# A change to a kernel

A Trainium2 kernel in Tile for eight cores. Each change is traced through the code before it is run; then its result is given, and at the end why.

## The inputs

From the reference program:

~~~python
kernel_name = 'mk_seq_postln_d1_jaxref_r4_91b065'
~~~

The reference program's inputs, by name, type and shape, before any split over the cores:

~~~text
L0_attn_hidden_states: bfloat16 [8, 1024, 256]
L0_attn_Wq: bfloat16 [256, 256]
L0_attn_bq: bfloat16 [256]
L0_attn_Wk: bfloat16 [256, 256]
L0_attn_bk: bfloat16 [256]
L0_attn_Wv: bfloat16 [256, 256]
L0_attn_bv: bfloat16 [256]
L0_attn_Wo: bfloat16 [256, 256]
L0_attn_bo: bfloat16 [256]
L0_ffn_ln1_g: bfloat16 [256]
L0_ffn_ln1_b: bfloat16 [256]
L0_ffn_w1: bfloat16 [1024, 256]
L0_ffn_b1: bfloat16 [1024]
L0_ffn_ln2_g: bfloat16 [1024]
L0_ffn_ln2_b: bfloat16 [1024]
L0_ffn_w2: bfloat16 [256, 1024]
L0_ffn_b2: bfloat16 [256]
~~~

## The kernel

This version passes the check below. Lines that stand in the diff are not repeated here, as marked.

~~~python
from contextlib import ExitStack
import concourse.bass as bass
from concourse import mybir
from concourse.libnrt import (
    PhysicalAddress,
    get_dma_mask_from_physical,
    logical_to_physical_core_id,
)
ACT = mybir.ActivationFunctionType
ALU = mybir.AluOpType
AX = mybir.AxisListType
ENG = mybir.EngineType
BF16 = mybir.dt.bfloat16
F32 = mybir.dt.float32
EPS = 1e-5
CORES = ("core_a", "core_b", "hbm")
def input_shard_spec():
    return {
        "L0_attn_hidden_states": (CORES, None, None),
        "L0_ffn_w1": (CORES, None),
        "L0_ffn_w2": (None, CORES),
        "L0_ffn_ln2_g": (CORES,),
        "L0_ffn_ln2_b": (CORES,),
    }
def kernel(tc, ins, outs):
    nc = tc.nc
    out = outs[0]
    x = ins["L0_attn_hidden_states"]
    PE, DVE, SC, GP = nc.tensor, nc.vector, nc.scalar, nc.gpsimd
    with ExitStack() as ctx:
        cst = ctx.enter_context(tc.tile_pool(name="cst", bufs=1))
        wrk = ctx.enter_context(tc.tile_pool(name="wrk", bufs=3))
        ps_mm = ctx.enter_context(tc.tile_pool(name="psmm", bufs=8, space=bass.MemoryType.PSUM))
        def T(shape, dt, name):
            return cst.tile(shape, dt, name=name)
        def mm():
            return ps_mm.tile([128, 512], F32, name="mmps", tag="mm")
# ... lines 38 to 50 stand in the diff
        cc = ctx.enter_context(
            tc.collective(replica_groups=[list(range(8))], shared_outs=shared, sems=4 + NCH))
        sem_sc, sem_t1, sem_t2, sem_p4 = cc.sems[0:4]
        sem_o = cc.sems[4:]
        def peer(arm, r):
            base = arm.logical - arm.logical % 8
            phys = logical_to_physical_core_id(base + r, arm.node_id_4)
            return PhysicalAddress.from_phys(phys, node_id=arm.node_id_4), phys
        def push(arm, dst, src, sem, r):
            pa, phys = peer(arm, r)
            mask = get_dma_mask_from_physical(arm.pa.phys, phys)
            cc.remote_dma(dst, src, remote_sem=sem, pid=pa.pnc, routing_id=pa.rid, dma_engine_mask=mask)
            return bin(mask).count("1")
        def push_all(arm, dst, src, sem):
            near, far = [], []
            cross = 0
            for d in range(8):
                pa, phys = peer(arm, d)
                mask = get_dma_mask_from_physical(arm.pa.phys, phys)
                one = bass.Dst(dst, rid=pa.rid, pnc=pa.pnc, write_sem=sem.sem)
                if mask == 0xFFFF:
                    near.append(one)
                else:
                    far.append(one)
                    cross |= mask
            assert len(near) == 4 and len(far) == 4 and bin(cross).count("1") == 8
            cc.remote_dma_fused([
                bass.RemoteDMATransfer(dma_engine_mask=0xFFFF & ~cross, src=bass.Src(src), dsts=near),
                bass.RemoteDMATransfer(dma_engine_mask=cross, src=bass.Src(src), dsts=far),
            ])
        x_sb = T([128, 8, 256], BF16, "x_sb")
        xv = x[0, :, :].rearrange("(p t) d -> p t d", t=8)
        wn = {nm: T([128, 2, 256], BF16, nm + "_n") for nm in ("Wk", "Wv", "Wq", "Wo")}
# ... lines 84 to 132 stand in the diff
                         pattern=[[-16, 8]], channel_multiplier=1)
        GP.affine_select(out=hm8[:], in_=hm8[:], compare_op=ALU.is_ge, fill=0.0, base=15,
                         pattern=[[16, 8]], channel_multiplier=-1)
        dsel = T([128, 1152], BF16, "dsel")
        GP.memset(dsel[:], 0.0)
# ... lines 138 to 144 stand in the diff
        def w_transpose(nm, dst, ev):
            tp = tpt()
            for dc in range(2):
                for c in range(2):
                    PE.transpose(tp[:, dc, c * 128:(c + 1) * 128], wn[nm][:, c, dc * 128:(dc + 1) * 128], ident[:])
            ev(dst[:], tp[:, :, 0:256])
        def x_transpose(pr, ev):
            tp = tpt()
            for tt in range(2):
                for dc in range(2):
# ... lines 155 to 161 stand in the diff
            for tt in range(2):
                t = pr * 2 + tt
# ... lines 164 to 192 stand in the diff
            qps[n, g] = pq
# ... lines 194 to 318 stand in the diff
            for c in range(4):
                for g in range(2):
                    o = c * 256 + g * 128
                    PE.matmul(dn[:, 0:128], dsel[:, o:o + 128], q_sb[:, g, (n * 4 + c) * 128:(n * 4 + c + 1) * 128],
                              start=(k == 0), stop=(k == 7))
                    k += 1
            return dn
        def den_act(dn):
            ln = wrk.tile([128, 128], F32, name="lnz")
            z = wrk.tile([128, 128], BF16, name="zz")
            SC.activation(ln[:], dn[:, 0:128], ACT.Ln, bias=eps6[:])
            SC.activation(z[:], ln[:], ACT.Exp, scale=-1.0)
            return z
        def normq(n, z):
            for g in range(2):
                zb = mm()
                for c in range(4):
                    PE.matmul(zb[:, c * 128:(c + 1) * 128], emv[:, c, g, :], z[:], start=True, stop=True)
                ns = slice(n * 512, (n + 1) * 512)
                DVE.tensor_tensor(out=qn[:, g, ns], in0=q_sb[:, g, ns], in1=zb[:], op=ALU.mult)
        pkv = mm()
        for g in range(2):
# ... lines 341 to 380 stand in the diff
        t2raw = T([128, 256], BF16, "t2raw")
        p4s = T([128, 4], F32, "p4s")
# ... lines 383 to 502 stand in the diff
        sz = T([128, 8], F32, "sz")
        rf = T([128, 8], F32, "rf")
        def ffn1(n, j):
            ns = slice(n * 512, (n + 1) * 512)
            pf = mm()
# ... lines 508 to 531 stand in the diff
            DVE.scalar_tensor_tensor(out=zbuf[t][:], in0=p[:, 0:256], scalar=rs[:, c], in1=xc[:, t, :],
                                     op0=ALU.mult, op1=ALU.add)
        def tail_sq(t):
            c = slice(t, t + 1)
            jk = wrk.tile([128, 256], F32, name="jk2")
            DVE.tensor_tensor_reduce(out=jk[:], in0=zbuf[t][:], in1=zbuf[t][:], scale=1.0 / 256.0, scalar=EPS,
                                     op0=ALU.mult, op1=ALU.add, accum_out=sz[:, c])
# ... lines 539 to 545 stand in the diff
            ts = slice(t0, t0 + n)
# ... lines 547 to 604 stand in the diff
        tail(8)
        tail(9)
~~~

## The check

Each version is built for the chip and then run in the instruction-level simulator with its race detector on. The run must end, and the outputs must be finite and agree with the reference within bounds. A version can fail by a data race, a semaphore race, a deadlock, NaN or inf, wrong values, a read of memory that it has not written, or a refusal by the build. The simulator fills memory that was never written with NaN and refuses most reads of bytes that still belong to an earlier tile. Tile gives a tile its slot at its first write; tiles of one tag take their slots in the order in which the code first writes them, while other ready work may be reordered; a deadlock over slots is found when the kernel is built. The race detector takes semaphore waits and drains, with what follows from them, as order. Queue order serves between TensorE's matmuls and transposes, except in the row-tile case below; on another engine it does not order a compute instruction's write after an earlier compute instruction's read, whatever the distance. It also counts as data races, when nothing orders them, two engines on one PSUM bank and 32-partition quadrant, reads included; two matmuls from different row tiles of one tiling mode into one bank and quadrant; and two Pool instructions in which different Q7 cores both read or both write the same 16 partitions, the cores being counted from each operand's start partition. A wait on an engine's compute instruction covers its earlier compute instructions. Most reads of SBUF or PSUM bytes last written under another tensor's name are refused, padding included.

## Change 1, to the kernel above

~~~diff
--- before.py
+++ after.py
@@ -38,13 +38,13 @@
         def tpt():
             return ps_mm.tile([128, 2, 512], BF16, name="tpps", tag="mm")
         po_t = mm
-        CHUNKS = [(0, 2), (2, 2), (4, 2), (6, 1), (7, 1)]
+        CHUNKS = [(0, 1), (1, 1), (2, 1), (3, 1), (4, 1), (5, 1), (6, 1), (7, 1)]
         NCH = len(CHUNKS)
         recv = [T([128, 8, n * 256], BF16, "recv%d" % k) for k, (_, n) in enumerate(CHUNKS)]
         sc_all = T([128, 8, 2], F32, "sc_all")
         t1_all = T([128, 8, 2, 128], BF16, "t1_all")
         t2c = T([128, 8, 258], BF16, "t2c")
-        DVE.memset(t2c[:, :, 256:257], 1.0 / 1024.0)
+        DVE.memset(t2c[:, :, 256:258], 1.0 / 1024.0)
         p4_all = T([128, 8, 4], F32, "p4_all")
         shared = [sc_all[:], t1_all[:], t2c[:], p4_all[:]] + [r[:] for r in recv]
         ctx.enter_context(tc.manual_schedule())
@@ -84,49 +84,53 @@
         wsh = T([128, 512], BF16, "wsh")
         def wload(eng, nm):
             eng.dma_start(wn[nm][:], ins["L0_attn_" + nm][:, :].rearrange("(c p) d -> p c d", p=128))
+        bpad = T([128, 512], BF16, "bpad")
+        DVE.memset(bpad[:], 0.0)
+        DVE.memset(bpad[32:33, :], 1.0)
         wload(nc.scalar, "Wk")
-        bkpad = T([128, 256], BF16, "bkpad")
-        DVE.memset(bkpad[:], 0.0)
         nc.sync.dma_start(x_sb[:, 0:2, :], xv[:, 0:2, :])
-        nc.sync.dma_start(bkpad[0:1, :], ins["L0_attn_bk"][:].unsqueeze(0))
+        nc.sync.dma_start(wsh[:, 0:256], ins["L0_ffn_w1"][:, :])
         nc.scalar.dma_start(wsh[:, 256:512].rearrange("p (c h) -> p c h", c=2),
                             ins["L0_ffn_w2"][:, :].rearrange("(c p) h -> p c h", p=128))
         nc.sync.dma_start(x_sb[:, 2:4, :], xv[:, 2:4, :])
-        nc.sync.dma_start(wsh[:, 0:256], ins["L0_ffn_w1"][:, :])
+        nc.scalar.dma_start(bpad[0:1, 0:256], ins["L0_attn_bk"][:].unsqueeze(0))
         nc.sync.dma_start(x_sb[:, 4:6, :], xv[:, 4:6, :])
         nc.sync.dma_start(x_sb[:, 6:8, :], xv[:, 6:8, :])
         wload(nc.sync, "Wq")
+        nc.sync.dma_start(bpad[0:1, 256:512], ins["L0_attn_bq"][:].unsqueeze(0))
         wload(nc.sync, "Wv")
         wload(nc.sync, "Wo")
         SC.preload_act_table_set("natural_log_exp_and_others")
-        ident_f = T([128, 128], F32, "ident_f")
+        vrows = T([128, 128], BF16, "vrows")
+        DVE.memset(vrows[:], 0.0)
         warm = T([128, 128], BF16, "warm")
         DVE.memset(warm[:], 0.0)
-        vrows = T([128, 128], BF16, "vrows")
-        DVE.memset(vrows[:], 0.0)
-        ones = T([128, 128], BF16, "ones")
+        ones = T([128, 512], BF16, "ones")
         DVE.memset(ones[:], 1.0)
         ones_f = T([128, 128], F32, "ones_f")
         DVE.memset(ones_f[:], 1.0)
+        o128 = T([128, 128], BF16, "o128")
+        DVE.memset(o128[:], 1.0 / 128.0)
         eps6 = T([128, 1], F32, "eps6")
         DVE.memset(eps6[:], 1e-6)
+        neg1 = T([128, 1], F32, "neg1")
+        DVE.memset(neg1[:], -1.0)
+        eps2 = T([128, 1], F32, "eps2")
+        DVE.memset(eps2[:], EPS * EPS)
+        inv1024 = T([128, 1], BF16, "inv1024")
+        DVE.memset(inv1024[:], 1.0 / 1024.0)
         ident = T([128, 128], BF16, "ident")
         GP.memset(ident[:], 0.0)
         GP.affine_select(out=ident[:], in_=ident[:], compare_op=ALU.not_equal, fill=1.0, base=0,
                          pattern=[[-1, 128]], channel_multiplier=1)
-        vrowb = T([128, 128], BF16, "vrowb")
-        DVE.memset(vrowb[:], 0.0)
         off = {}
-        def rows(dst, eng, lst):
-            r0 = 0
-            for nm, n in lst:
-                eng.dma_start(dst[r0:r0 + n, :], ins[nm][:].rearrange("(c p) -> c p", p=128))
-                off[nm] = r0
-                r0 += n
-        rows(vrows, GP, [("L0_attn_bq", 2), ("L0_attn_bv", 2), ("L0_ffn_ln2_g", 1), ("L0_ffn_ln2_b", 1)])
-        bo_b = T([128, 256], BF16, "bo_b")
-        nc.sync.dma_start(bo_b[:], ins["L0_attn_bo"][:].partition_broadcast(128))
-        rows(vrowb, nc.sync, [("L0_ffn_ln1_g", 2), ("L0_ffn_ln1_b", 2), ("L0_ffn_b1", 8), ("L0_ffn_b2", 2)])
+        r0 = 0
+        for nm, n in [("L0_attn_bv", 2), ("L0_attn_bo", 2), ("L0_ffn_ln2_g", 1), ("L0_ffn_ln2_b", 1),
+                      ("L0_ffn_ln1_g", 2), ("L0_ffn_ln1_b", 2), ("L0_ffn_b1", 8), ("L0_ffn_b2", 2)]:
+            nc.sync.dma_start(vrows[r0:r0 + n, :], ins[nm][:].rearrange("(c p) -> c p", p=128))
+            off[nm] = r0
+            r0 += n
+        NV = r0
         hm8 = T([128, 8], BF16, "hm8")
         GP.memset(hm8[:], 1.0)
         GP.affine_select(out=hm8[:], in_=hm8[:], compare_op=ALU.is_ge, fill=0.0, base=0,
@@ -138,7 +142,7 @@
         wkT = T([128, 2, 256], BF16, "wkT")
         wvT = T([128, 2, 256], BF16, "wvT")
         wqT = T([128, 2, 256], BF16, "wqT")
-        woT = T([128, 2, 256], BF16, "woT")
+        woC = T([128, 2, 256], BF16, "woC")
         xT = T([128, 2, 1024], BF16, "xT")
         k_sb = T([128, 8, 256], BF16, "k_sb")
         q_sb = T([128, 2, 1024], BF16, "q_sb")
@@ -155,7 +159,7 @@
                     PE.transpose(tp[:, dc, tt * 128:(tt + 1) * 128],
                                  x_sb[:, pr * 2 + tt, dc * 128:(dc + 1) * 128], ident[:])
             ev(xT[:, :, pr * 256:(pr + 1) * 256], tp[:, :, 0:256])
-        kps = {}
+        kps, fe = {}, {}
         def k_proj(pr):
             pk = mm()
             kps[pr] = pk
@@ -164,29 +168,25 @@
                 sl = slice(t * 128, (t + 1) * 128)
                 o = pk[:, tt * 256:(tt + 1) * 256]
                 PE.matmul(o, xT[:, 0, sl], wkT[:, 0, :], start=True, stop=False)
-                PE.matmul(o, ones[:], bkpad[:], start=False, stop=False)
-                PE.matmul(o, xT[:, 1, sl], wkT[:, 1, :], start=False, stop=True)
-        fr, fe = {}, {}
-        def k_relu(pr):
-            fr[pr] = wrk.tile([128, 512], F32, name="rk")
-            SC.activation(fr[pr][:], kps[pr][:], ACT.Relu, scale=-1.0)
+                PE.matmul(o, xT[:, 1, sl], wkT[:, 1, :], start=False, stop=False)
+                PE.matmul(o, ones[:, 0:128], bpad[:, 0:256], start=False, stop=True)
         def k_exp(pr):
             fe[pr] = wrk.tile([128, 512], BF16, name="ek")
-            SC.activation(fe[pr][:], fr[pr][:], ACT.Exp, scale=-1.0)
+            SC.activation(fe[pr][:], kps[pr][:], ACT.Exp, bias=neg1[:])
         def k_max(pr):
-            DVE.scalar_tensor_tensor(out=k_sb[:, pr * 2:pr * 2 + 2, :].rearrange("p t d -> p (t d)"), in0=kps[pr][:],
-                                     scalar=1.0, in1=fe[pr][:], op0=ALU.add, op1=ALU.max)
-        hps = po_t()
-        ksps = po_t()
+            DVE.scalar_tensor_tensor(out=k_sb[:, pr * 2:pr * 2 + 2, :].rearrange("p t d -> p (t d)"), in0=fe[pr][:],
+                                     scalar=1.0, in1=kps[pr][:], op0=ALU.min, op1=ALU.max)
+        hps = mm()
+        ksps = mm()
         def h_acc(pr):
             for tt in range(2):
                 t = pr * 2 + tt
+                for g in range(2):
+                    PE.matmul(ksps[:, g:g + 1], k_sb[:, t, g * 128:(g + 1) * 128], ones[:, 0:1],
+                              start=(t == 0 and g == 0), stop=(t == 7), skip_group_check=True)
                 for c in range(2):
                     PE.matmul(hps[:, c * 256:(c + 1) * 256], x_sb[:, t, c * 128:(c + 1) * 128], k_sb[:, t, :],
                               start=(t == 0 and c == 0), stop=(t == 7), skip_group_check=True)
-                for g in range(2):
-                    PE.matmul(ksps[:, g:g + 1], k_sb[:, t, g * 128:(g + 1) * 128], ones[:, 0:1],
-                              start=(t == 0 and g == 0), stop=(t == 7), skip_group_check=True)
         qps = {}
         def q_proj(n, g):
             pq = mm()
@@ -194,125 +194,124 @@
             ns = slice(n * 512, (n + 1) * 512)
             gs = slice(g * 128, (g + 1) * 128)
             for dc in range(2):
-                PE.matmul(pq[:], wqT[:, dc, gs], xT[:, dc, ns], start=(dc == 0), stop=(dc == 1))
-        def q_relu(n, g):
-            fr[n, g] = wrk.tile([128, 512], F32, name="rq")
-            SC.activation(fr[n, g][:], qps[n, g][:], ACT.Relu, scale=-1.0, bias=nbq[:, g:g + 1])
+                PE.matmul(pq[:], wqT[:, dc, gs], xT[:, dc, ns], start=(dc == 0), stop=False)
+            PE.matmul(pq[:], bpad[:, 256 + g * 128:256 + (g + 1) * 128], ones[:], start=False, stop=True)
         def q_exp(n, g):
             fe[n, g] = wrk.tile([128, 512], BF16, name="eq")
-            SC.activation(fe[n, g][:], fr[n, g][:], ACT.Exp, scale=-1.0)
+            SC.activation(fe[n, g][:], qps[n, g][:], ACT.Exp, bias=neg1[:])
         def q_max(n, g):
-            DVE.scalar_tensor_tensor(out=q_sb[:, g, n * 512:(n + 1) * 512], in0=qps[n, g][:], scalar=bq1[:, g:g + 1],
-                                     in1=fe[n, g][:], op0=ALU.add, op1=ALU.max)
+            DVE.scalar_tensor_tensor(out=q_sb[:, g, n * 512:(n + 1) * 512], in0=fe[n, g][:], scalar=1.0,
+                                     in1=qps[n, g][:], op0=ALU.min, op1=ALU.max)
         wps = mm()
         for _ in range(24):
             PE.matmul(wps[:, 0:128], warm[:], warm[:], start=True, stop=True)
         absum = T([128, 2], F32, "absum")
         junk = T([128, 256], BF16, "junk")
         sc_send = T([128, 2], F32, "sc_send")
-        absum = T([128, 2], F32, "absum")
-        junk = T([128, 256], BF16, "junk")
-        sc_send = T([128, 2], F32, "sc_send")
-        DVE.tensor_copy(ident_f[:], ident[:])
         w_transpose("Wk", wkT, DVE.tensor_copy)
         x_transpose(0, DVE.tensor_copy)
-        x_transpose(1, DVE.tensor_copy)
         for i in range(2):
             SC.activation(junk[:], wsh[:, i * 256:(i + 1) * 256], ACT.Abs, accum_out=absum[:, i:i + 1])
+        x_transpose(1, DVE.tensor_copy)
         k_proj(0)
         pa = mm()
         PE.matmul(pa[:, 0:2], ones_f[:], absum[:], start=True, stop=True)
-        x_transpose(2, DVE.tensor_copy)
         DVE.tensor_copy(sc_send[:], pa[:, 0:2])
         for arm in tc.SwitchCoreId([ENG.Pool], n=256):
             push_all(arm, sc_all[:, arm.logical % 8, :], sc_send[:], sem_sc)
-        hm = T([128, 8, 16], BF16, "hm")
-        GP.tensor_copy(hm[:], hm8[:].unsqueeze(2).to_broadcast([128, 8, 16]))
-        hmf = hm[:].rearrange("p a b -> p (a b)")
+        x_transpose(2, DVE.tensor_copy)
+        k_proj(1)
+        x_transpose(3, DVE.tensor_copy)
+        k_exp(0)
+        k_proj(2)
+        k_exp(1)
+        k_max(0)
+        k_proj(3)
+        k_exp(2)
+        k_max(1)
+        k_exp(3)
         cmat = T([128, 2, 256], BF16, "cmat")
         GP.memset(cmat[:], -1.0 / 256.0)
         for c in range(2):
             GP.affine_select(out=cmat[:, c, :], in_=cmat[:, c, :], compare_op=ALU.not_equal,
                              fill=1.0 - 1.0 / 256.0, base=c * 128, pattern=[[-1, 256]], channel_multiplier=1)
+        hm = T([128, 8, 16], BF16, "hm")
+        GP.tensor_copy(hm[:], hm8[:].unsqueeze(2).to_broadcast([128, 8, 16]))
+        hmf = hm[:].rearrange("p a b -> p (a b)")
         emat = T([128, 4, 16, 16], BF16, "emat")
         GP.tensor_copy(emat[:], ident[:].rearrange("p (c r) -> p c r", r=32)[:, :, 0:16].unsqueeze(3)
                        .to_broadcast([128, 4, 16, 16]))
         emv = emat[:].rearrange("p c (g b) i -> p c g (b i)", g=2)
         nhalf = T([128, 8], F32, "nhalf")
         GP.memset(nhalf[:], -0.5)
-        xbo = T([128, 8, 256], F32, "xbo")
-        def x_bo(ts):
-            for t in ts:
-                GP.tensor_tensor(out=xbo[:, t, :], in0=x_sb[:, t, :], in1=bo_b[:], op=ALU.add)
-        x_bo(range(8))
-        k_relu(0)
-        k_proj(1)
-        k_relu(1)
-        k_exp(0)
-        x_transpose(3, DVE.tensor_copy)
-        k_proj(2)
-        k_max(0)
-        k_relu(2)
-        k_exp(1)
         w_transpose("Wq", wqT, DVE.tensor_copy)
-        k_proj(3)
-        k_max(1)
-        cols = T([128, 8], F32, "cols")
-        colb = T([128, 16], F32, "colb")
+        h_acc(0)
+        k_max(2)
+        q_proj(0, 0)
+        q_exp(0, 0)
+        h_acc(1)
+        k_max(3)
+        cols = T([128, 32], F32, "cols")
+        bocol = T([128, 2], BF16, "bocol")
+        lnb = T([128, 1], BF16, "lnb")
         def col(nm, i=0, n=1):
-            tl = cols if nm in ("L0_attn_bq", "L0_attn_bv", "L0_ffn_ln2_g", "L0_ffn_ln2_b") else colb
-            return tl[:, off[nm] + i:off[nm] + i + n]
-        def columns(dst, src, n):
-            tpv = tpt()
-            PE.transpose(tpv[:, 0, 0:128], src[:], ident[:])
-            DVE.tensor_copy(dst[:], tpv[:, 0, 0:n])
-        columns(cols, vrows, 8)
-        nbq = T([128, 2], F32, "nbq")
-        bq1 = T([128, 2], F32, "bq1")
-        DVE.tensor_scalar(nbq[:], col("L0_attn_bq", 0, 2), -1.0, None, ALU.mult)
-        DVE.tensor_scalar(bq1[:], col("L0_attn_bq", 0, 2), 1.0, None, ALU.add)
-        k_relu(3)
-        k_exp(2)
-        k_exp(3)
-        h_acc(0)
-        q_proj(0, 0)
+            return cols[:, off[nm] + i:off[nm] + i + n]
         q_proj(0, 1)
-        h_acc(1)
+        q_exp(0, 1)
+        h_acc(2)
+        w_transpose("Wv", wvT, SC.copy)
+        tpv = tpt()
+        PE.transpose(tpv[:, 0, 0:128], vrows[:], ident[:])
+        DVE.tensor_copy(cols[:], tpv[:, 0, 0:32])
+        h_acc(3)
+        q_proj(1, 0)
+        pwo = mm()
+        for dc in range(2):
+            for c in range(2):
+                PE.matmul(pwo[:, dc * 256:(dc + 1) * 256], wn["Wo"][:, c, dc * 128:(dc + 1) * 128], cmat[:, c, :],
+                          start=(c == 0), stop=(c == 1))
         ksum = T([128, 2], F32, "ksum")
         h_sb = T([128, 2, 256], BF16, "h_sb")
         kvm = T([128, 2, 128], BF16, "kvm")
         bvm = T([128, 2, 128], BF16, "bvm")
-        r_sb = T([128, 2, 256], F32, "r_sb")
+        dk = T([128, 2, 128], BF16, "dk")
+        r_b = T([128, 2, 256], BF16, "r_b")
         m_sb = T([128, 2, 256], BF16, "m_sb")
         qn = T([128, 2, 1024], BF16, "qn")
+        bocb = T([128, 256], BF16, "bocb")
+        for g in range(2):
+            GP.tensor_scalar(bvm[:, g, :], hmf, col("L0_attn_bv", g), None, ALU.mult)
+        q_max(0, 0)
+        DVE.tensor_copy(ksum[:], ksps[:, 0:2])
+        SC.copy(h_sb[:, 0, :], hps[:, 0:256])
+        DVE.tensor_copy(h_sb[:, 1, :], hps[:, 256:512])
+        SC.copy(woC[:].rearrange("p c d -> p (c d)"), pwo[:])
+        for g in range(2):
+            DVE.tensor_scalar(
+                dsel[:].rearrange("p (c r) -> p c r", r=288)[:, :, g * 136:g * 136 + 8],
+                hm8[:].unsqueeze(1).to_broadcast([128, 4, 8]), ksum[:, g:g + 1], None, ALU.mult)
+        q_max(0, 1)
         cc.wait_inc(sem_sc, 64, acquire=[sc_all[:]])
         s2 = T([128, 2], F32, "s2")
         delta = T([128, 2], F32, "delta")
         thr = T([128, 2], F32, "thr")
         nthr = T([128, 2], F32, "nthr")
         gd = T([128, 1], F32, "gd")
-        lnb = T([128, 1], BF16, "lnb")
-        inv1024 = T([128, 1], BF16, "inv1024")
+        thi = T([128, 512], BF16, "thi")
+        tlo = T([128, 512], BF16, "tlo")
         tq = T([128, 512], BF16, "tq")
-        tlo = T([128, 512], BF16, "tlo")
-        k_max(2)
-        k_max(3)
-        w_transpose("Wv", wvT, DVE.tensor_copy)
-        h_acc(2)
-        q_relu(0, 0)
-        q_relu(0, 1)
-        q_exp(0, 0)
-        q_exp(0, 1)
-        h_acc(3)
-        DVE.tensor_reduce(out=s2[:], in_=sc_all[:].rearrange("p r f -> p f r"), op=ALU.add, axis=AX.X)
-        DVE.tensor_scalar(thr[:], s2[:], 0.5 / 262144.0, 0.5e-5, ALU.mult, ALU.max)
-        DVE.tensor_scalar(nthr[:], s2[:], -0.5 / 262144.0, -0.5e-5, ALU.mult, ALU.min)
-        DVE.tensor_scalar(delta[:], s2[:], 1.0 / 262144.0, 1e-5, ALU.mult, ALU.max)
-        DVE.tensor_copy(h_sb[:].rearrange("p c d -> p (c d)"), hps[:])
-        q_proj(1, 0)
-        q_relu(1, 0)
-        q_exp(1, 0)
-        w_transpose("Wo", woT, DVE.tensor_copy)
+        def scales():
+            DVE.tensor_reduce(out=s2[:], in_=sc_all[:].rearrange("p r f -> p f r"), op=ALU.add, axis=AX.X)
+            DVE.tensor_scalar(thr[:], s2[:], 0.5 / 262144.0, 0.5e-5, ALU.mult, ALU.max)
+            DVE.tensor_scalar(nthr[:], s2[:], -0.5 / 262144.0, -0.5e-5, ALU.mult, ALU.min)
+            DVE.tensor_scalar(delta[:], s2[:], 1.0 / 262144.0, 1e-5, ALU.mult, ALU.max)
+            DVE.tensor_tensor(out=gd[:], in0=col("L0_ffn_ln2_g"), in1=delta[:, 1:2], op=ALU.mult)
+        def quant(i):
+            sl = slice(i * 256, (i + 1) * 256)
+            w = wsh[:, sl]
+            DVE.tensor_scalar(thi[:, sl], w, thr[:, i:i + 1], None, ALU.is_gt)
+            DVE.tensor_scalar(tlo[:, sl], w, nthr[:, i:i + 1], None, ALU.is_lt)
+            DVE.tensor_tensor(out=tq[:, sl], in0=thi[:, sl], in1=tlo[:, sl], op=ALU.subtract)
         def den(n):
             dn = mm()
             k = 0
@@ -341,40 +340,28 @@
             gs = slice(g * 128, (g + 1) * 128)
             for dc in range(2):
                 PE.matmul(pkv[:, gs], wvT[:, dc, gs], h_sb[:, dc, gs], start=(dc == 0), stop=(dc == 1))
-        DVE.tensor_copy(ksum[:], ksps[:, 0:2])
         for g in range(2):
-            DVE.tensor_scalar(
-                dsel[:].rearrange("p (c r) -> p c r", r=288)[:, :, g * 136:g * 136 + 8],
-                hm8[:].unsqueeze(1).to_broadcast([128, 4, 8]), ksum[:, g:g + 1], None, ALU.mult)
-        for g in range(2):
-            DVE.tensor_scalar(bvm[:, g, :], hmf, col("L0_attn_bv", g), None, ALU.mult)
+            DVE.tensor_tensor(out=kvm[:, g, :], in0=pkv[:, g * 128:(g + 1) * 128], in1=hmf, op=ALU.mult)
         pr_ = mm()
         for g in range(2):
-            PE.matmul(pr_[:, g * 256:(g + 1) * 256], bvm[:, g, :], woT[:, g, :], start=True, stop=True)
-        SC.copy(r_sb[:].rearrange("p g d -> p (g d)"), pr_[:])
-        q_max(0, 0)
+            PE.matmul(pr_[:, g * 256:(g + 1) * 256], bvm[:, g, :], woC[:, g, :], start=True, stop=True)
+        SC.copy(r_b[:].rearrange("p g d -> p (g d)"), pr_[:])
+        dn0 = den(0)
+        z0 = den_act(dn0)
         for g in range(2):
-            DVE.tensor_tensor(out=kvm[:, g, :], in0=pkv[:, g * 128:(g + 1) * 128], in1=hmf, op=ALU.mult)
-        q_max(0, 1)
-        q_proj(1, 1)
-        q_relu(1, 1)
-        q_exp(1, 1)
+            DVE.tensor_scalar(dk[:, g, :], ident[:], ksum[:, g:g + 1], None, ALU.mult)
         pm = mm()
         for g in range(2):
-            PE.matmul(pm[:, g * 256:(g + 1) * 256], kvm[:, g, :], woT[:, g, :], start=True, stop=True)
-        dn0 = den(0)
-        thi = T([128, 512], BF16, "thi")
-        for i in range(2):
-            w = wsh[:, i * 256:(i + 1) * 256]
-            DVE.tensor_scalar(thi[:, i * 256:(i + 1) * 256], w, thr[:, i:i + 1], None, ALU.is_gt)
-            DVE.tensor_scalar(tlo[:, i * 256:(i + 1) * 256], w, nthr[:, i:i + 1], None, ALU.is_lt)
-        DVE.tensor_tensor(out=gd[:], in0=col("L0_ffn_ln2_g"), in1=delta[:, 1:2], op=ALU.mult)
-        DVE.tensor_tensor(out=tq[:], in0=thi[:], in1=tlo[:], op=ALU.subtract)
-        for g in range(2):
-            DVE.scalar_tensor_tensor(out=m_sb[:, g, :], in0=r_sb[:, g, :], scalar=ksum[:, g:g + 1],
-                                     in1=pm[:, g * 256:(g + 1) * 256], op0=ALU.mult, op1=ALU.add)
-        z0 = den_act(dn0)
-        DVE.memset(inv1024[:], 1.0 / 1024.0)
+            PE.matmul(pm[:, g * 256:(g + 1) * 256], kvm[:, g, :], woC[:, g, :], start=True, stop=False)
+            PE.matmul(pm[:, g * 256:(g + 1) * 256], dk[:, g, :], r_b[:, g, :], start=False, stop=True)
+        scales()
+        quant(0)
+        normq(0, z0)
+        SC.copy(m_sb[:].rearrange("p g d -> p (g d)"), pm[:])
+        q_exp(1, 0)
+        q_proj(1, 1)
+        q_exp(1, 1)
+        DVE.tensor_copy(bocol[:], col("L0_attn_bo", 0, 2))
         DVE.tensor_copy(lnb[:], col("L0_ffn_ln2_b"))
         t1s = T([128, 2, 128], BF16, "t1s")
         t2s = T([128, 256], BF16, "t2s")
@@ -383,120 +370,116 @@
         tp = tpt()
         for dc in range(2):
             PE.transpose(tp[:, dc, 0:128], tq[:, dc * 128:(dc + 1) * 128], ident[:])
+        pbo = mm()
+        for c in range(2):
+            PE.matmul(pbo[:, 0:256], bocol[:, c:c + 1].to_broadcast([128, 128]), cmat[:, c, :], start=(c == 0), stop=(c == 1))
+        SC.copy(bocb[:], pbo[:, 0:256])
+        DVE.tensor_copy(t1s[:], tp[:, :, 0:128])
+        quant(1)
+        for arm in tc.SwitchCoreId([ENG.Pool], n=256):
+            push_all(arm, t1_all[:, arm.logical % 8, :, :], t1s[:], sem_t1)
+        hn = T([128, 8, 256], BF16, "hn")
+        xc = T([128, 8, 256], F32, "xc")
+        hT = T([128, 2, 1024], BF16, "hT")
+        st = T([128, 8, 6], F32, "st")
+        mv = T([128, 8, 2], F32, "mv")
+        lnv = T([128, 4], F32, "lnv")
+        rin = T([128, 2, 8], F32, "rin")
+        rr = T([128, 2, 8], F32, "rr")
+        py = {}
+        def y_pre(pr):
+            py[pr] = mm()
+            for tt in range(2):
+                sl = slice((pr * 2 + tt) * 128, (pr * 2 + tt + 1) * 128)
+                o = py[pr][:, tt * 256:(tt + 1) * 256]
+                PE.matmul(o, o128[:], bocb[:], start=(tt == 0), stop=False, skip_group_check=True)
+                for c in range(2):
+                    PE.matmul(o, xT[:, c, sl], cmat[:, c, :], start=False, stop=False, skip_group_check=True)
+        def y_mm(pr):
+            for tt in range(2):
+                sl = slice((pr * 2 + tt) * 128, (pr * 2 + tt + 1) * 128)
+                o = py[pr][:, tt * 256:(tt + 1) * 256]
+                for g in range(2):
+                    PE.matmul(o, qn[:, g, sl], m_sb[:, g, :], start=False, stop=(g == 1), skip_group_check=True)
+        def yt(t):
+            return py[t // 2][:, (t % 2) * 256:(t % 2) * 256 + 256]
+        def y_var(t, eng):
+            if eng is SC:
+                jk = wrk.tile([128, 256], BF16, name="jka")
+                SC.activation(jk[:], yt(t), ACT.Square, scale=1.0 / 16.0, accum_out=mv[:, t, 1:2])
+            else:
+                DVE.bn_stats(st[:, t, :], yt(t))
+                DVE.bn_aggr(mv[:, t, :], st[:, t, :])
+        def r_in(i, ts):
+            if i == 0:
+                DVE.tensor_scalar(rin[:, 0, ts], mv[:, ts, 1], EPS, None, ALU.add)
+            else:
+                DVE.tensor_scalar(rin[:, 1, ts], mv[:, ts, 1], 1.0 + EPS, EPS * EPS, ALU.mult, ALU.add)
+        def y_norm(t):
+            DVE.tensor_scalar(hn[:, t, :], yt(t), rr[:, 1, t:t + 1], None, ALU.mult)
+        def h_tr(n, engs):
+            for dc in range(2):
+                tp = tpt()
+                for i in range(4):
+                    PE.transpose(tp[:, 0, i * 128:(i + 1) * 128], hn[:, n * 4 + i, dc * 128:(dc + 1) * 128], ident[:])
+                o = hT[:, dc, n * 512:(n + 1) * 512]
+                if engs[dc] is SC:
+                    SC.activation(o, tp[:, 0, :], ACT.Identity,
+                                  scale=col("L0_ffn_ln1_g", dc), bias=col("L0_ffn_ln1_b", dc))
+                else:
+                    DVE.tensor_scalar(o, tp[:, 0, :], col("L0_ffn_ln1_g", dc), col("L0_ffn_ln1_b", dc),
+                                      ALU.mult, ALU.add)
+        s4 = T([128, 4], F32, "s4")
+        ccol = T([128, 4], BF16, "ccol")
+        cmb = T([128, 256], BF16, "cmb")
+        crow = T([128, 256], F32, "crow")
+        t2f = T([128, 256], BF16, "t2f")
+        def x1_res(n):
+            for t in range(n * 4, n * 4 + 4):
+                DVE.scalar_tensor_tensor(out=xc[:, t, :], in0=yt(t), scalar=rr[:, 0, t:t + 1], in1=crow[:],
+                                         op0=ALU.mult, op1=ALU.add)
+        y_pre(0)
+        y_pre(1)
+        y_mm(0)
+        y_mm(1)
+        q_max(1, 0)
+        q_max(1, 1)
         p2 = mm()
         for c in range(2):
             PE.matmul(p2[:, 0:256], tq[:, 256 + c * 128:256 + (c + 1) * 128], cmat[:, c, :], start=(c == 0), stop=(c == 1))
+        for t in (0, 2):
+            y_var(t, SC)
+        for t in (1, 3):
+            y_var(t, DVE)
+        z1 = den_act(den(1))
+        SC.activation(lnv[:], mv[:, 0:4, 1], ACT.Ln, scale=1.0 + EPS, bias=eps2[:])
+        SC.activation(rr[:, 1, 0:4], lnv[:], ACT.Exp, scale=-0.5)
+        r_in(0, slice(0, 4))
+        GP.tensor_tensor(out=rr[:, 0, 0:4], in0=rin[:, 0, 0:4], in1=nhalf[:, 0:4], op=ALU.pow)
         SC.activation(t2s[:], p2[:, 0:256], ACT.Identity, scale=gd[:])
         SC.copy(t2raw[:], p2[:, 0:256])
-        normq(0, z0)
-        DVE.tensor_copy(t1s[:], tp[:, :, 0:128])
+        SC.preload_act_table_set("gelu_and_others")
         pp = mm()
         for c in range(2):
             PE.matmul(pp[:, c:c + 1], t2raw[:, c * 128:(c + 1) * 128], lnb[:], start=True, stop=True)
         for c in range(2):
             PE.matmul(pp[:, 2 + c:3 + c], t2s[:, c * 128:(c + 1) * 128], inv1024[:], start=True, stop=True)
-        q_max(1, 0)
+        for t in range(4):
+            y_norm(t)
         DVE.tensor_copy(p4s[:], pp[:, 0:4])
         for arm in tc.SwitchCoreId([ENG.Pool], n=256):
-            r = arm.logical % 8
-            push_all(arm, t1_all[:, r, :, :], t1s[:], sem_t1)
-            push_all(arm, p4_all[:, r, :], p4s[:], sem_p4)
+            push_all(arm, p4_all[:, arm.logical % 8, :], p4s[:], sem_p4)
+        h_tr(0, (DVE, DVE))
+        y_pre(2)
+        y_pre(3)
+        normq(1, z1)
+        y_mm(2)
+        y_mm(3)
         cc.wait_inc(sem_t1, 64, acquire=[t1_all[:]])
         cc.wait_inc(sem_p4, 64, acquire=[p4_all[:]])
-        q_max(1, 1)
-        y_sb = T([128, 8, 256], F32, "y_sb")
-        hn = T([128, 8, 256], BF16, "hn")
-        xc = T([128, 8, 256], F32, "xc")
-        hT = T([128, 2, 1024], BF16, "hT")
-        st = T([128, 8, 6], F32, "st")
-        mv = T([128, 8, 2], F32, "mv")
-        rin = T([128, 8, 2], F32, "rin")
-        rr = T([128, 8, 2], F32, "rr")
-        def y_mm(pr):
-            py = mm()
-            for tt in range(2):
-                t = pr * 2 + tt
-                for g in range(2):
-                    PE.matmul(py[:, tt * 256:(tt + 1) * 256], qn[:, g, t * 128:(t + 1) * 128], m_sb[:, g, :],
-                              start=(g == 0), stop=(g == 1))
-            return py
-        def y_stat(pr, py):
-            t0 = pr * 2
-            ts = slice(t0, t0 + 2)
-            DVE.tensor_tensor(out=y_sb[:, ts, :], in0=py[:].rearrange("p (t d) -> p t d", t=2),
-                              in1=xbo[:, ts, :], op=ALU.add)
-            for t in (t0, t0 + 1):
-                DVE.bn_stats(st[:, t, :], y_sb[:, t, :])
-            for t in (t0, t0 + 1):
-                DVE.bn_aggr(mv[:, t, :], st[:, t, :])
-            DVE.tensor_scalar(rin[:, ts, 0], mv[:, ts, 1], EPS, None, ALU.add)
-            DVE.tensor_scalar(rin[:, ts, 1], mv[:, ts, 1], 1.0 + EPS, EPS * EPS, ALU.mult, ALU.add)
-            GP.tensor_tensor(out=rr[:, ts, :], in0=rin[:, ts, :], in1=nhalf[:, 0:4].rearrange("p (a b) -> p a b", b=2),
-                             op=ALU.pow)
-        def y_norm(pr):
-            for t in (pr * 2, pr * 2 + 1):
-                DVE.tensor_scalar(hn[:, t, :], y_sb[:, t, :], mv[:, t, 0:1], rr[:, t, 1:2], ALU.subtract, ALU.mult)
-        def h_tr(n):
-            for dc in range(2):
-                tp = tpt()
-                for i in range(4):
-                    PE.transpose(tp[:, 0, i * 128:(i + 1) * 128], hn[:, n * 4 + i, dc * 128:(dc + 1) * 128], ident[:])
-                o = hT[:, dc, n * 512:(n + 1) * 512]
-                if dc == 0:
-                    SC.activation(o, tp[:, 0, :], ACT.Identity,
-                                  scale=col("L0_ffn_ln1_g", dc), bias=col("L0_ffn_ln1_b", dc))
-                else:
-                    DVE.tensor_scalar(o, tp[:, 0, :], col("L0_ffn_ln1_g", dc), col("L0_ffn_ln1_b", dc),
-                                      ALU.mult, ALU.add)
-        def x1_res(n):
-            for t in range(n * 4, n * 4 + 4):
-                DVE.tensor_scalar(xc[:, t, :], y_sb[:, t, :], mv[:, t, 0:1], rr[:, t, 0:1], ALU.subtract, ALU.mult)
-        def xc_add(n):
-            for t in range(n * 4, n * 4 + 4):
-                GP.tensor_tensor(out=xc[:, t, :], in0=xc[:, t, :], in1=crow[:], op=ALU.add)
-        s4 = T([128, 4], F32, "s4")
-        ccol = T([128, 4], BF16, "ccol")
-        cmb = T([128, 256], BF16, "cmb")
-        crow = T([128, 256], F32, "crow")
-        def gather_cols():
-            DVE.tensor_reduce(out=s4[:], in_=p4_all[:].rearrange("p r f -> p f r"), op=ALU.add, axis=AX.X)
-            b2c = col("L0_ffn_b2", 0, 2)
-            DVE.scalar_tensor_tensor(out=ccol[:, 0:2], in0=s4[:, 0:2], scalar=delta[:, 1:2], in1=b2c,
-                                     op0=ALU.mult, op1=ALU.add)
-            DVE.tensor_copy(ccol[:, 2:4], s4[:, 2:4])
-        def gather_mm():
-            pb = mm()
-            for qi in range(2):
-                for c in range(2):
-                    PE.matmul(pb[:, qi * 256:(qi + 1) * 256],
-                              ccol[:, qi * 2 + c:qi * 2 + c + 1].to_broadcast([128, 128]), cmat[:, c, :],
-                              start=(c == 0), stop=(c == 1))
-            SC.copy(cmb[:], pb[:, 256:512])
-            SC.copy(crow[:], pb[:, 0:256])
-        t2f = T([128, 256], BF16, "t2f")
-        def gather_sub():
-            DVE.tensor_tensor(out=t2f[:], in0=t2s[:], in1=cmb[:], op=ALU.subtract)
-            for arm in tc.SwitchCoreId([ENG.Pool], n=256):
-                push_all(arm, t2c[:, arm.logical % 8, 0:256], t2f[:], sem_t2)
-            cc.wait_inc(sem_t2, 64, acquire=[t2c[:]])
-        py0 = y_mm(0)
-        py1 = y_mm(1)
-        z1 = den_act(den(1))
-        SC.preload_act_table_set("gelu_and_others")
-        columns(colb, vrowb, 16)
-        y_stat(0, py0)
-        y_stat(1, py1)
-        y_norm(0)
-        gather_cols()
-        y_norm(1)
-        gather_mm()
-        h_tr(0)
-        gather_sub()
-        normq(1, z1)
-        x1_res(0)
         gT = T([128, 8, 1024], BF16, "gT")
-        osb = T([128, 8, 256], BF16, "osb")
-        ss = T([128, 8], F32, "ss")
+        g2 = T([128, 8, 1024], BF16, "g2")
+        osb = [T([128, n * 256], BF16, "osb%d" % k) for k, (_, n) in enumerate(CHUNKS)]
         nv = T([128, 8], F32, "nv")
         vv = T([128, 8], F32, "vv")
         rs = T([128, 8], F32, "rs")
@@ -508,24 +491,27 @@
             for dc in range(2):
                 PE.matmul(pf[:], t1_all[:, j, dc, :], hT[:, dc, ns], start=(dc == 0), stop=(dc == 1))
             SC.activation(gT[:, j, ns], pf[:], ACT.Gelu, scale=delta[:, 0:1], bias=col("L0_ffn_b1", j))
-        def ffn2_mm(t, p, js):
+        def g_sq(n, j, eng):
+            ns = slice(n * 512, (n + 1) * 512)
+            if eng is SC:
+                SC.activation(g2[:, j, ns], gT[:, j, ns], ACT.Square)
+            else:
+                eng.tensor_tensor(out=g2[:, j, ns], in0=gT[:, j, ns], in1=gT[:, j, ns], op=ALU.mult)
+        po = {}
+        def ffn2(t, js):
+            if t not in po:
+                po[t] = mm()
+            p = po[t]
             sl = slice(t * 128, (t + 1) * 128)
             for j in js:
                 PE.matmul(p[:, 0:257], gT[:, j, sl], t2c[:, j, 0:257], start=(j == 0), stop=(j == 7), skip_group_check=True)
-                PE.matmul(p[:, 384:512], gT[:, j, sl], gT[:, j, sl], start=False, stop=(j == 7), skip_group_check=True)
+                PE.matmul(p[:, 257:258], g2[:, j, sl], t2c[:, j, 257:258], start=False, stop=(j == 7), skip_group_check=True)
         zbuf = {}
-        def tail_diag(t, p):
-            jk = wrk.tile([128, 128], F32, name="jk")
-            DVE.tensor_tensor_reduce(out=jk[:], in0=p[:, 384:512], in1=ident_f[:], scale=1.0 / 1024.0, scalar=EPS,
-                                     op0=ALU.mult, op1=ALU.add, accum_out=ss[:, t:t + 1])
         def tail_nv(t, p):
             c = slice(t, t + 1)
-            DVE.scalar_tensor_tensor(out=nv[:, c], in0=p[:, 256:257], scalar=p[:, 256:257], in1=ss[:, c],
-                                     op0=ALU.mult, op1=ALU.subtract)
-        def tail_vv(t):
-            c = slice(t, t + 1)
-            DVE.tensor_scalar(vv[:, c], nv[:, c], -1.0, EPS, ALU.mult, ALU.max)
-            GP.tensor_tensor(out=rs[:, c], in0=vv[:, c], in1=nhalf[:, 0:1], op=ALU.pow)
+            DVE.tensor_scalar(nv[:, c], p[:, 256:257], p[:, 256:257], p[:, 257:258], ALU.mult, ALU.subtract)
+            DVE.tensor_scalar(vv[:, c], nv[:, c], 0.0, -1.0, ALU.min, ALU.mult)
+            GP.tensor_scalar(rs[:, c], vv[:, c], EPS, -0.5, ALU.add, ALU.pow)
         def tail_z(t, p):
             c = slice(t, t + 1)
             zbuf[t] = wrk.tile([128, 256], F32, name="zt")
@@ -539,7 +525,9 @@
             GP.tensor_tensor(out=rf[:, c], in0=sz[:, c], in1=nhalf[:, 0:1], op=ALU.pow)
         def tail_c(t):
             c = slice(t, t + 1)
-            DVE.tensor_scalar(osb[:, t, :], zbuf[t][:], rf[:, c], None, ALU.mult)
+            k = [i for i, (a, n) in enumerate(CHUNKS) if a <= t < a + n][0]
+            o = (t - CHUNKS[k][0]) * 256
+            DVE.tensor_scalar(osb[k][:, o:o + 256], zbuf[t][:], rf[:, c], None, ALU.mult)
         ov = out[:, :, :].rearrange("r (p t) d -> p r t d", t=8)
         def ship(k):
             t0, n = CHUNKS[k]
@@ -547,58 +535,75 @@
             for arm in tc.SwitchCoreId([ENG.Pool, ENG.SP], n=256):
                 r = arm.logical % 8
                 if r:
-                    push(arm, recv[k][:, r, :], osb[:, ts, :].rearrange("p t d -> p (t d)"), sem_o[k], 0)
+                    push(arm, recv[k][:, r, :], osb[k][:], sem_o[k], 0)
                 else:
                     cc.wait_entry_barrier(synchronizes=[recv[k][:]])
-                    nc.sync.dma_start(ov[:, 0, ts, :], osb[:, ts, :])
+                    nc.sync.dma_start(ov[:, 0, ts, :], osb[k][:].rearrange("p (t d) -> p t d", t=n))
                     total = sum(bin(get_dma_mask_from_physical(peer(arm, s)[1], arm.pa.phys)).count("1")
                                 for s in range(1, 8))
                     cc.wait_inc(sem_o[k], total, acquire=[recv[k][:]])
                     nc.sync.dma_start(ov[:, 1:8, ts, :], recv[k][:, 1:8, :].rearrange("p r (t d) -> p r t d", t=n))
-        for j in range(4):
+        def gather_t2():
+            DVE.tensor_reduce(out=s4[:], in_=p4_all[:].rearrange("p r f -> p f r"), op=ALU.add, axis=AX.X)
+            DVE.scalar_tensor_tensor(out=ccol[:, 0:2], in0=s4[:, 0:2], scalar=delta[:, 1:2],
+                                     in1=col("L0_ffn_b2", 0, 2), op0=ALU.mult, op1=ALU.add)
+            DVE.tensor_copy(ccol[:, 2:4], s4[:, 2:4])
+            pb = mm()
+            for qi in range(2):
+                for c in range(2):
+                    PE.matmul(pb[:, qi * 256:(qi + 1) * 256],
+                              ccol[:, qi * 2 + c:qi * 2 + c + 1].to_broadcast([128, 128]), cmat[:, c, :],
+                              start=(c == 0), stop=(c == 1))
+            DVE.tensor_tensor(out=t2f[:], in0=t2s[:], in1=pb[:, 256:512], op=ALU.subtract)
+            DVE.tensor_copy(crow[:], pb[:, 0:256])
+            for arm in tc.SwitchCoreId([ENG.Pool], n=256):
+                push_all(arm, t2c[:, arm.logical % 8, 0:256], t2f[:], sem_t2)
+            cc.wait_inc(sem_t2, 64, acquire=[t2c[:]])
+        ffn1(0, 0)
+        ffn1(0, 1)
+        for t in range(4, 8):
+            y_var(t, DVE)
+        r_in(0, slice(4, 8))
+        r_in(1, slice(4, 8))
+        gather_t2()
+        GP.tensor_tensor(out=rr[:, 1, 4:8], in0=rin[:, 1, 4:8], in1=nhalf[:, 0:4], op=ALU.pow)
+        GP.tensor_tensor(out=rr[:, 0, 4:8], in0=rin[:, 0, 4:8], in1=nhalf[:, 0:4], op=ALU.pow)
+        x1_res(0)
+        for t in range(4, 8):
+            y_norm(t)
+        for j in range(2, 6):
             ffn1(0, j)
-        py2 = y_mm(2)
-        py3 = y_mm(3)
-        y_stat(2, py2)
-        y_stat(3, py3)
-        y_norm(2)
-        xc_add(0)
-        for j in range(4, 8):
+        h_tr(1, (DVE, DVE))
+        x1_res(1)
+        for j in range(6, 8):
             ffn1(0, j)
-        y_norm(3)
-        po = {}
-        def ffn2(t, js):
-            if t not in po:
-                po[t] = mm()
-            ffn2_mm(t, po[t], js)
+        for j in range(8):
+            g_sq(0, j, DVE)
         def tail(t):
             if t < 8:
-                tail_diag(t, po[t])
                 tail_nv(t, po[t])
             if 0 <= t - 1 < 8:
                 tail_z(t - 1, po[t - 1])
-            if t < 8:
-                tail_vv(t)
-            if 0 <= t - 1 < 8:
                 tail_sq(t - 1)
             if 0 <= t - 2 < 8:
                 tail_c(t - 2)
                 for k, (t0, n) in enumerate(CHUNKS):
                     if t0 + n - 1 == t - 2:
                         ship(k)
-        ffn2(0, range(8))
-        h_tr(1)
-        x1_res(1)
-        xc_add(1)
-        tail(0)
-        todo = [(t, j) for t in range(1, 4) for j in range(8)]
-        for j, m in enumerate((2, 2, 3, 3, 3, 3, 4, 4)):
+        todo = [(t, j) for t in range(4) for j in range(8)]
+        for j, m in enumerate((0, 4, 4, 4, 4, 4, 4, 4)):
             ffn1(1, j)
+            g_sq(1, j, SC if j % 2 else DVE)
             for _ in range(m):
                 t, jj = todo.pop(0)
                 ffn2(t, [jj])
                 if jj == 7:
                     tail(t)
+        while todo:
+            t, jj = todo.pop(0)
+            ffn2(t, [jj])
+            if jj == 7:
+                tail(t)
         for t in range(4, 8):
             ffn2(t, range(8))
             tail(t)
~~~

### Trace

1. The hunks, in order.
 - Chunks: `CHUNKS` becomes eight single tiles, so `NCH` is 8, with eight `recv` tiles and 12 semaphores. The `t2c` memset covers columns 256:258.
 - Loads: `bpad` (row 0 biases, row 32 ones) replaces `bkpad`. One `vrows` replaces two tables. New constants are `o128`, `neg1`, `eps2` and a wider `ones`. `ident_f` and `bo_b` go.
 - Projections: the biases enter by matmul. The relu stages go, and `fe` is clamped by `min`.
 - Middle: reordered. `woC` is the centred Wo, `dk` is diag(ksum), `r_b` is bf16, and `scales`/`quant` are split out.
 - Attention tail: `y_pre`/`y_mm` accumulate x, bo and attention in PSUM tiles `py`. `y_sb` and `xbo` go. The t1 push is separated from the p4 push.
 - FFN: `g2` holds squares, a matmul into column 257 replaces the Gram diagonal, and `osb` is a list.
 - Final schedule: `todo` has 32 items, and `gather_t2` is merged.

2. Chunks. With n=1, `recv[k]` is [128, 8, 256] bf16, 4 KiB. Eight of them make 32 KiB, against 3×8 + 2×4 = 32 KiB before. `push(arm, recv[k][:, r, :], osb[k][:], ...)` has [128,256] on both sides. `sem_o = cc.sems[4:]` has 8 entries, one per chunk. For t=7, `tail_c` finds k=7 and o=0, and `tail(9)` ships k=7. Every chunk ships once, and each chunk's waits and pushes use its own semaphore. Closed.

3. Who writes `t2c` column 257 before `ffn2` reads it? `DVE.memset(t2c[:, :, 256:258], 1.0 / 1024.0)` does. Remote writes touch only `0:256`, so the constants survive.

4. ELU algebra. `ones[:, 0:128]` times `bpad[:, 0:256]` sums the partitions: row 0 is bk, row 32 is 1, the rest are zero. So PSUM holds u = k+1. `Exp` with `bias=neg1` gives e^k, and `min 1, max u` gives k+1 for k>0 and e^k below. For q, lhsT `bpad[:, 256+g*128...]` and rhs `ones[:]` give bq+1 per output partition over 512 columns. Both memsets and both row DMAs write `bpad` before its readers in the code, and the memset of row 32 starts on a quadrant boundary. In `k_max` only `in1` is PSUM, so the one-PSUM-tensor limit is kept. Closed.

5. `vrows`: 2+2+1+1+2+2+8+2 = 20 rows, and `cols` copies 32 columns; rows 20 to 31 are zero from the memset. The transpose fills 128 columns of `tpv`, so no unwritten byte is read. Does moving bv and ln2 loads to sync need a cast? bk, ln1 and x already go by sync into BF16 tiles, so bf16 input data is already what the kernel loads; the bias vectors share that treatment. No fault shown.

6. `woC`: lhsT `wn["Wo"][:, c, dc*128...]` contracts over the output feature with `cmat`, giving Woᵀ with output features centred. Values -1/256 and 255/256 are exact in bf16. `pm` adds kvm·woC and diag(ksum)·r, the former `r*ksum + pm`. Group g=1's `start=True` clears bits of the whole bank, but group g=0 is already stopped and only bits are cleared. Rounding ksum to bf16 costs about 0.4% of a bias term only.

7. `y_pre`: tt=0 has `start=True`, tt=1 has `start=False`. Would tt=1 add to stale data? The Trainium skill's PSUM page says the start matmul clears bits over the full 2 KiB bank for the written quadrants. Columns 256:512 therefore have clear bits, and their first matmul overwrites. Later `y_mm` adds. `o128` over 128 equal rows of `bocb` returns bo once. y is centred, so `Square` with scale 1/16, accumulated, is the variance. It lands in `mv[:, t, 1:2]`; column 0 of tiles 0 and 2 is unwritten, but no new line reads it. Tiles 4 to 7 take `bn_aggr`.

8. Bank sharing. `py[0]` is read by SC (t=0) and DVE (t=1), and `hps` halves by SC and DVE. Does anything order these reads? They lie in one PSUM tile each, and Tile serializes two engines' accesses to one bank within a tensor. The collision rule is thereby met.

9. PSUM slots, tag "mm", 8.
 - Start: `wps`, transposes and kps. `k_max(0)` precedes `k_proj(3)`, so few are held.
 - Before `pwo`: hps, ksps, q00, q01, q10 are held, pwo makes six; the transposes before it are evacuated.
 - Middle: `q_max(0,0)`, the `ksum` copy, the h_sb copies, the woC copy and `q_max(0,1)` leave q10 alone. Then pkv, pr_, dn0, pm and two zb pass through, and q11 joins.
 - y phase: q10, q11, py0, py1, then `q_max(1,*)` frees two. p2, dn and pp follow. Later py0 to py3 plus two zb make six, and pf/pb reach at most seven.
 - `x1_res(0)` and `x1_res(1)` free py before po starts. `tail_z(t-1)` frees po one tile later, so about two po and two pf are live.
 No first write needs a release that comes later in the code. Closed.

10. `wrk` tags, 3 slots. `ek`: the fourth is written by `k_exp(3)`, after `k_max(0)`. `eq`: the fourth is `q_exp(1,1)`, after `q_max(0,0)`. `zt`: `tail_z(t-1)` and `tail_c(t-2)` keep two. No cycle.

11. Quantisation order. `quant(0)` writes `tq[:, 0:256]` before the transposes, which read exactly those; `quant(1)` precedes `p2`, which reads 256:512. `gd` comes from `scales()` before `t2s`. `scales()` follows the sem_sc wait. `lnb`, `bocol` and `inv1024` are written before use.

12. Communication. Each fused push gives every destination 8 increments, and eight sources make 64, as waited. Pool pushes t1, then p4, then waits for both; no peer needs a later local instruction to send these. `gather_t2` pushes t2 before waiting, and the following Pool `pow` is not an input of t2f. No wait cycle.

13. `rr`: tiles 0–3 get column group 1 by Ln/Exp with `(1+EPS)*var + EPS²`, the same value as `r_in(1)`, and group 0 by Pool. Tiles 4–7 get both by Pool. `x1_res` reads group 0, `y_norm` group 1. All slices are written. The last Exp precedes the gelu preload.

14. `ffn2`: j=0 starts on `0:257`; column 257 has a clear bit, so `start=False` overwrites at j=0 and adds afterwards. It equals Σg²/1024. `tail_nv` has three PSUM operands, but two are pointer scalars of one dtype, which the Trainium skill's PSUM page does not count. nv = mean² − E[g²], vv = max(−nv, 0), and rs adds EPS before the power. `GP.tensor_scalar` reads SBUF only. All `g_sq(0, j)` precede `ffn2` of t<4. For m = 0 then 4×7, 28 items go in the loop and 4 in the `while`; t≥4 follows every `g_sq(1, j)`.

15. Space: g2 adds 16 KiB; xbo and y_sb remove 16 KiB, and rk/rq remove 12 KiB. There is no growth to worry about. `cmb` is now never written or read, so no access depends on it.

16. No fault survives. The riskiest new access is the split accumulation in `py`, read by SC and DVE; it closes on `start=(tt == 0)` clearing the whole bank and on Tile's serialization within a tensor. Residual doubt lies in builder checks on Pool `tensor_scalar` with `pow` and in rounding. The forecast is a pass.

Verdict before the run: it passes the check (chance of passing: 82 in 100).

### Result

The version was refused by the build.

~~~text
AssertionError: tensor_scalar on nc.gpsimd: op0=add and op1=pow must each be one of bypass, add, subtract, mult, max, min, is_equal, is_gt, is_ge, is_le, is_lt, the Pool engine's TENSOR_SCALAR op set (neuron-cc: NCC_IXCG966 "Instruction engine check failed (Pool)"; a bit-vector op pair is a Vector-engine-only form there, NCC_IBIR766). not_equal and the bit-vector ops run on nc.vector.tensor_scalar; divide, pow, mod and abs_max on neither engine's tensor_scalar
~~~

## Trying a fix

The message refuses a Pool `tensor_scalar` whose op0 is add and op1 is pow, since pow is in neither engine's `tensor_scalar` op set. The only such line is `GP.tensor_scalar(rs[:, c], vv[:, c], EPS, -0.5, ALU.add, ALU.pow)` in `tail_nv`, which the change put in place of `GP.tensor_tensor(..., in1=nhalf[:, 0:1], op=ALU.pow)`. Moving it to DVE would be refused too. Other printed powers are Pool `tensor_tensor` instructions with `nhalf`. `vv` is max(-nv, 0), and `nv` no longer contains EPS, so a repair must supply max(-nv, 0) + EPS before the power. Splitting the line does this: an allowed single-op add of EPS on Pool, then the `tensor_tensor` power. Folding EPS into the clamp as max(-nv, EPS) would alter small variances, and dropping the clamp could leave a negative base.

~~~diff
--- before.py
+++ after.py
@@ -512,5 +512,6 @@
             DVE.tensor_scalar(nv[:, c], p[:, 256:257], p[:, 256:257], p[:, 257:258], ALU.mult, ALU.subtract)
             DVE.tensor_scalar(vv[:, c], nv[:, c], 0.0, -1.0, ALU.min, ALU.mult)
-            GP.tensor_scalar(rs[:, c], vv[:, c], EPS, -0.5, ALU.add, ALU.pow)
+            GP.tensor_scalar(vv[:, c], vv[:, c], EPS, None, ALU.add)
+            GP.tensor_tensor(out=rs[:, c], in0=vv[:, c], in1=nhalf[:, 0:1], op=ALU.pow)
         def tail_z(t, p):
             c = slice(t, t + 1)
~~~

Both replacement forms already stand in the kernel: Pool `tensor_scalar` with None builds `bvm`, and `tail_c`'s factor `rf` comes from Pool `tensor_tensor` with pow. The in-place add keeps each lane on its own core, and Tile tracks `vv`. No tile is added and the value is unchanged. The build stopped here, so a race, slot or value fault in the large reordered schedule could still be hidden; that is the main doubt. Chance of passing: 76 in 100.

The patched version produced NaN or inf.

~~~text
concourse.bass_interp.WorkerFailure: Worker process crashed during simulation: 1 (exit code 1)
Worker 1 raised bass_rust.NonfiniteError: dt.float32@mmps_576_set:[[512, 128], [1, 512]]_acted has 64 nonfinite elements, 0.09765625%
~~~

### A second try, on top of the first

The first fault is gone: the build now accepts the power, and a fault it hid shows. On worker 1, 64 of the 128 × 512 values of a whole `mmps` tile, 0.09765625%, are not finite. The message names no instruction; `acted` likely means an activation's result. The likely source is the unbounded `ACT.Exp` with `bias=neg1[:]` in `k_exp` and `q_exp`: it reads u = k + 1 over a whole tile and exceeds fp32 range once k passes about 88.7. The change removed the relu stages, which kept that argument at or below zero; `ALU.min` in `k_max` and `q_max` caps only afterwards. NaN entering a matmul would likely fill whole rows or columns. A repair must bound the argument before Exp. Taking min(u, 1) into an fp32 tile does so in both places and keeps `neg1` and the bias matmuls.

~~~diff
--- before.py
+++ after.py
@@ -173,5 +173,7 @@
         def k_exp(pr):
             fe[pr] = wrk.tile([128, 512], BF16, name="ek")
-            SC.activation(fe[pr][:], kps[pr][:], ACT.Exp, bias=neg1[:])
+            rk = wrk.tile([128, 512], F32, name="rk")
+            DVE.tensor_scalar(rk[:], kps[pr][:], 1.0, None, ALU.min)
+            SC.activation(fe[pr][:], rk[:], ACT.Exp, bias=neg1[:])
         def k_max(pr):
             DVE.scalar_tensor_tensor(out=k_sb[:, pr * 2:pr * 2 + 2, :].rearrange("p t d -> p (t d)"), in0=fe[pr][:],
@@ -199,5 +201,7 @@
         def q_exp(n, g):
             fe[n, g] = wrk.tile([128, 512], BF16, name="eq")
-            SC.activation(fe[n, g][:], qps[n, g][:], ACT.Exp, bias=neg1[:])
+            rq = wrk.tile([128, 512], F32, name="rq")
+            DVE.tensor_scalar(rq[:], qps[n, g][:], 1.0, None, ALU.min)
+            SC.activation(fe[n, g][:], rq[:], ACT.Exp, bias=neg1[:])
         def q_max(n, g):
             DVE.scalar_tensor_tensor(out=q_sb[:, g, n * 512:(n + 1) * 512], in0=fe[n, g][:], scalar=1.0,
~~~

The exponent's argument is now at most 0, so Exp stays within 0 to 1, and the later min and max give the same ELU plus one. The `rk` and `rq` tiles return 12 KiB per partition, which the passing kernel also held. Each tile's last reader directly follows its write, so three slots suffice. The main doubt is whether the unnamed instruction was this Exp; races or value errors later in the kernel also remain possible. Chance of passing: 71 in 100.

The patched version passed the check.

The last run confirms that the patched version builds and runs to the end with finite, matching values; it was not run on a chip. The power split cures the refusal, and bounding Exp's argument cures the non-finite values. The second patch gives up part of the removal of the relu stages: each ELU again has an elementwise pass before Exp, now on DVE. The `k_exp` and `q_exp` hunks were not tested apart, so neither alone is proven necessary.

## Why change 1 failed

Two rules decide the case. The first comes from the message: each op of a `tensor_scalar` has to be in its engine's op set, and a legal first op does not excuse the second. Before the change the exponent came from a tensor, `nhalf`, and EPS had already been added on DVE through `scalar=EPS` in `tail_diag`. The refusal comes when the first `tail(t)` calls `tail_nv`, whatever the data.

The second rule comes from the second message: the simulator also stops at a non-finite value in between, not only at the output. Algebraically `min(e^k, 1)` hides an overflow, because an infinite e^k becomes 1 and `max` then takes k + 1. The infinity has still been computed. By that algebra the bound removes a non-finite value in between that the simulator refuses; no run showed a wrong output from it. The old code took Exp of `-relu(-k)`, so it could not arise. The message does not name the instruction, but the run with the argument bounded in `k_exp` and `q_exp` passes, which bears this reading out.

On a chip. The build refuses this version, so no program exists and nothing reaches a chip.

The trace in hindsight. Step 14 went wrong. It passed the line with "`GP.tensor_scalar` reads SBUF only", testing the memory of the operands but not the op pair. Step 16 then named "builder checks on Pool `tensor_scalar` with `pow`" as residual doubt and still forecast a pass. The op list is not printed before the run, but the code gave a warning: every other printed `ALU.pow`, old and new, is in a `GP.tensor_tensor` against `nhalf`, a tile filled with -0.5. The one line that dropped that form should have been weighed above the `py` accumulation.

Step 4 went wrong as well. Its ELU algebra holds in exact arithmetic, but it closed without asking how large e^k may become before `min` caps it, although the removed relu stages had bounded exactly that.

Step 12's "then waits for both" is false: by default `cc.wait_inc` only declares that the semaphore will gain its count and holds no engine, so Pool does not stop there, and this core's later accesses to the buffers in `acquire=` wait. That error has no part in either fault.

To carry over. When a change folds an operation into a two-op `tensor_scalar`, check each ALU op against that engine's op set as well as the operands' memory. Here an `ALU.pow` kept everywhere else as `tensor_tensor` against `nhalf` was the sign that the scalar form is not available. When a change moves a clamp from before an exponential to after it, check the range of the exponential's argument too: equal algebra does not keep the value in between finite.
